# A change to a kernel

A Trainium2 kernel in raw Bass. Each change is traced through the code before it is run; then its result is given, and at the end why.

## The inputs

From the reference program:

~~~python
kernel_name = 'mk_lm_tower_d1_tok_ids768_r4_bd8a55'
~~~

The reference program's inputs, by name, type and shape:

~~~text
x: int32 [16, 128]
itok_BS_0_15: int32 [16, 128]
itok_BS_0_3: int32 [16, 128]
itok_BS_0_9999: int32 [16, 128]
itok_BS_0_2047: int32 [16, 128]
fside_BS_age_tau: float32 [16, 128]
fside_BS_delays_tau: float32 [16, 128]
L0_tok_word_table: float32 [8000, 192]
L0_tok_modalities_table: float32 [16, 192]
L0_tok_seg_table: float32 [4, 192]
L0_tok_npi_table: float32 [2500, 192]
L0_tok_posi_table: float32 [512, 192]
L0_tok_age_w: float32 [1, 191]
L0_tok_age_b: float32 [191]
L0_tok_age_w0: float32 [1, 1]
L0_tok_age_b0: float32 [1]
L0_tok_delay_w: float32 [1, 191]
L0_tok_delay_b: float32 [191]
L0_tok_delay_w0: float32 [1, 1]
L0_tok_delay_b0: float32 [1]
L0_tok_ln_gamma: float32 [192]
L0_tok_ln_beta: float32 [192]
L0_attn_qkv_w: float32 [576, 192]
L0_attn_qkv_b: float32 [576]
L0_attn_proj_w: float32 [192, 192]
L0_attn_proj_b: float32 [192]
L0_attn_q_norm_w: float32 [16]
L0_attn_k_norm_w: float32 [16]
L0_ffn_ln_w: float32 [192]
L0_ffn_w_router: float32 [192, 16]
L0_ffn_wi: float32 [16, 192, 768]
L0_ffn_wo: float32 [16, 768, 192]
~~~

## The kernel

This version passes the check below. Parts that the changes do not touch are left out, as marked.

~~~python
from contextlib import ExitStack
import concourse.bass as bass
from concourse import mybir
F32 = mybir.dt.float32
BF16 = mybir.dt.bfloat16
I32 = mybir.dt.int32
U32 = mybir.dt.uint32
ALU = mybir.AluOpType
ACT = mybir.ActivationFunctionType
AX = mybir.AxisListType.X
P = 128
NSEQ = 16
D = 192
HALF = D // 2
HEADS = 12
HD = D // HEADS
GROUPS = 3
CHUNKS = HEADS // GROUPS
HPAD = 32
NE = 16
CAP = 64
FF = 768
FC = FF // P
SLOTS = NSEQ * CAP
BT = P
SPLIT = SLOTS // BT
NLISTS = NE * SPLIT
D2 = D - P
WI2 = FF // 2
WI_COLS = FF + WI2
WO_COLS = FC * D
WCOL = WI_COLS + WO_COLS
REST = (slice(D2, P), slice(0, D2))
REST_D = (slice(P, D), slice(0, D2))
GW = GROUPS * HPAD
MODAL_V, SEG_V, WORD_V, NPI_V, POS_V = 16, 4, 8000, 2500, 512
T2V = D - 1
NPAIR = NSEQ // 2
NLATE = NSEQ * P // BT - 1
NTILE = NE + NLATE
NGROW = 6
ROW = 2 * D + 1
BIG = float(1 << 20)
RSQRT_BITS = 1597463007.0
ROUND = 12582912.0
TWO_PI = 6.283185307179586
TWO_PI_BELOW = 6.283185
LN_EPS, NORM_EPS, RMS_EPS = 1e-12, 1e-5, 1e-6
SHARED = 13188
ARENA_FIRST = 9
WCOL_SPARE = 2816
ARENA_SPARE = 384
WCOL_REST = 256
def tower_kernel(nc, t, out):
    assert SPLIT == 8 and NLATE == 15 and NTILE == 31
    ctx = ExitStack()
    with ctx:
        def sb(name, shape, dt=F32):
            return ctx.enter_context(nc.sbuf_tensor(name, shape, dt))
        sems = {}
        def sem(name):
            if name not in sems:
                sems[name] = ctx.enter_context(nc.semaphore("s_" + name))
            return sems[name]
# ... lines 65 to 67 left out
        def carver(ap, start, end):
            at = [start]
            def carve(cols):
                a = at[0]
                at[0] += cols
                assert at[0] <= end, (at[0], end)
                return ap[:, a:a + cols]
            return carve
        arena = carver(weights, ARENA_FIRST * WCOL + ARENA_SPARE, NE * WCOL)
        share_a = carver(shared, 0, SHARED)
# ... lines 78 to 93 left out
        nT = oT
        probsT = [share_a(HEADS * P) for _ in range(2)]
        wqkv = share_a(2 * 3 * D)[0:HALF + 1, :].rearrange("p (k f) -> p k f", k=2)
        wproj = share_a(2 * D)[0:HALF + 1, :].rearrange("p (k f) -> p k f", k=2)
        w_now = [share_b(WCOL) for _ in range(2)]
        grow_low = [share_b(ROW) for _ in range(2)]
        share_b(2 * WCOL - 2 * ROW)
        share_a(4 * WCOL - 4992 - HEADS * HPAD)
        row = [share_a(ROW) for _ in range(2)]
        h1 = [share_a(D) for _ in range(2)]
        x2 = [share_a(D) for _ in range(2)]
        o_sb = [share_a(D) for _ in range(2)]
        hid = share_b(FF)
        hidT = share_b(FC * P)
        res = [share_b(D) for _ in range(2)]
        gT = share_b(2 * P)
        grow = [share_b(ROW) for _ in range(NGROW - 2)] + grow_low
        ident = sb("ident", [P, P])
        identb = sb("identb", [P, 3, P], BF16)
        guard16 = [sb(f"guard16{u}", [P, GW], BF16) for u in range(2)]
        guardT = [sb(f"guardT{u}", [GW, P], BF16) for u in range(2)]
        wrout = sb("wrout", [HALF, 2, NE])
        vectors = sb("vectors", [P, 7, D])
        t2v_w, t2v_b = vectors[:, 0:2, :], vectors[:, 2:4, :]
        gamma_bc, beta_bc, lnw_bc = (vectors[:, k, :] for k in (4, 5, 6))
# ... lines 119 to 130 left out
        pair_small = sb("small", [P, 2, 160])
        small = [pair_small[:, u, :] for u in range(2)]
# ... lines 133 to 138 left out
        logit_all, firsts = (routing(NSEQ * NE) for _ in range(2))
# ... lines 140 to 158 left out
        psum = [ctx.enter_context(nc.psum_tensor(f"psum{u}", [P, 4, 512], F32)) for u in range(2)]
        psum_s = [psum[u][:, 0:3, :] for u in range(2)]
        psum_m = [psum[u][:, 3, :] for u in range(2)]
        def cols(tile, start, n):
            return tile[:, start:start + n]
        def both(start):
            return pair_small[:, :, start]
        STATS, MV, RSTD1, MV2, RSTD2, MV3, RSTD3, SSQ, RSTDN = 0, 8, 10, 12, 14, 16, 18, 20, 22
        NMR1, NMR2, NMR3, STATS3, RSUM, TOP, NEGTOP, EXPS, ZSUM, ONEH, SCR = 24, 25, 26, 28, 72, 84, 92, 93, 109, 110, 126
        TOPF, PRIO, BASE, KEEP, DEST, SPLITNO, RSTD3P = 144, 145, 146, 147, 148, 149, 150
        pair_dram = nc.dram_tensor("pair_rows", [MODAL_V * SEG_V, D], F32).ap()
        rows = nc.dram_tensor("token_rows", [NSEQ * P, ROW], F32).ap()
        lists = nc.dram_tensor("expert_lists", [BT * NLISTS, 1], I32).ap()
        def freed(eng, semaphore, value):
            if not isinstance(value, int) or value > 0:
                eng.wait_ge(semaphore, value)
        def seqs(i):
            return [(u, 2 * i + u) for u in range(2)]
        def odd_start(i):
            return isinstance(i, int) and i in (1, 3)
        def terms_of(i, u):
            return terms_odd[u] if odd_start(i) else terms[u]
        def terms_free(eng, i):
            freed(eng, sem("summed"), (0, 0, 2, 4, 6)[i] if isinstance(i, int) and i < 5 else 2 * i)
        def gathered(i, u):
            if odd_start(i):
                return sem(f"gathered_odd{u}"), 32 * (i + 1)
            return sem(f"gathered{u}"), 32 * (i + 2) if isinstance(i, int) and i < 5 else 64 * (i - 1)
        def live(i):
            return not isinstance(i, int) or 0 <= i < NPAIR
        def phase_a(eng, ahead, turn):
            for i in range(-ahead, 1):
                turn(i)
            with eng.Fori(1, NPAIR - ahead) as i:
                turn(i)
            for i in range(NPAIR - ahead, NPAIR):
                turn(i)
        def tokens_of(q):
            return list_sb[:, q:q + 1] if q < NE else blk_token[:, q - NE:q - NE + 1]
        def count_ps(b, u):
            n0, k = BATCHES[b]
            return psum_s[u][:, 0, 0:k * NE] if b else psum_m[u][:, NE:NE + k * NE]
        EARLY = 3
        FILL_A, FILL_B = 4, 4
        BATCHES = ((0, NSEQ - 4), (NSEQ - 4, 2), (NSEQ - 2, 2))
        assert ARENA_FIRST - EARLY == NPAIR - 2
        N_CONST = 6
        LG = 0
# ... lines 207 to 209 left out
            def load(name, dst, src):
                sp.dma_start(dst, src).then_inc(sem(name), 16)
# ... lines 212 to 226 left out
            def load_expert(e):
                loaded = sem(f"weights{e}")
                for b in range(2):
                    f = slice(b * WI2, (b + 1) * WI2)
                    sp.dma_start(w_by_expert[:, e, f], t["wi"][e][b * D2:b * D2 + P, f]).then_inc(loaded, 16)
                    sp.dma_start(w_by_expert[REST[b], e, FF:WI_COLS],
                                 t["wi"][e][REST_D[b], f]).then_inc(loaded, 16)
                sp.dma_start(w_by_expert[:, e, WI_COLS:WCOL].rearrange("p (k f) -> p k f", k=FC),
                             t["wo"][e].rearrange("(k p) f -> p k f", p=P)).then_inc(loaded, 16)
            def load_expert_at(e):
                at = e * WCOL
                for b in range(2):
                    f = slice(b * WI2, (b + 1) * WI2)
                    sp.dma_start(weights[:, bass.ds(at + b * WI2, WI2)],
                                 t["wi"][bass.ds(e, 1), b * D2:b * D2 + P, f].rearrange("o p f -> p (o f)")).then_inc(sem("weights"), 16)
                    sp.dma_start(weights[REST[b], bass.ds(at + FF, WI2)],
                                 t["wi"][bass.ds(e, 1), REST_D[b], f].rearrange("o p f -> p (o f)")).then_inc(sem("weights"), 16)
                sp.dma_start(weights[:, bass.ds(at + WI_COLS, WO_COLS)].rearrange("p (k f) -> p k f", k=FC),
                             t["wo"][bass.ds(e, 1), :, :].rearrange("o (k p) f -> p (o k) f", p=P)).then_inc(sem("weights"), 16)
            def store_and_load(i, experts):
                for u, n in seqs(i):
                    sp.wait_ge(sem("out0"), n + 1)
                    sp.dma_start(out[bass.ds(n * P, P), :], x2[u]).then_inc(sem("out_plain"), 16)
                    sp.dma_start(rows[bass.ds(n * P, P), :], row[u]).then_inc(sem("out_plain"), 16)
                for e in experts:
                    load_expert_at(e)
# ... lines 253 to 270 left out
            sp.wait_ge(sem("out_plain"), 32 * (NSEQ - 2))
            sp.wait_ge(sem("rows_last"), 32)
            sp.wait_ge(sem("out_last"), 32)
# ... lines 274 to 276 left out
        def _(pool):
# ... lines 278 to 280 left out
            def arrived(name, value):
                if isinstance(value, int):
                    pool.wait_ge(sem(name), value)
                else:
                    pool.wait_ge(sem(name), turn[name])
                    pool.reg_add(turn[name], turn[name], 1)
# ... lines 287 to 307 left out
            G = nc.gpsimd
# ... lines 309 to 323 left out
            def power(i, src, eps, made, done):
                pool.wait_ge(sem(made), 2 * i + 2)
                G.tensor_tensor(both(src[0]), both(src[0]), eps_of[:, eps, :], ALU.add).then_inc(sem(done + "_eps"), 1)
                pool.wait_ge(sem(done + "_eps"), i + 1)
                G.tensor_tensor(both(src[1]), both(src[0]), mhalf[:, :], ALU.pow).then_inc(sem(done), 1)
            def enlist(b, first, past):
                pool.wait_ge(sem("token_all"), 1)
                pool.wait_ge(sem("lists0"), 16)
                pool.wait_ge(sem("dest"), b + 1)
                for n in range(first, past):
                    G.indirect_dma_start(
                        out=lists, out_offset=bass.IndirectOffsetOnAxis(ap=slot_all[:, n:n + 1], axis=0),
                        in_=token_all[:, n:n + 1], in_offset=None, bounds_check=BT * NLISTS - 1, oob_is_err=False,
                    ).then_inc(sem("listed"), 16)
            def turn_pair(i):
                opening, opened = (isinstance(i, int) and i == k for k in (-3, -2))
                if live(i + 2) and not opened:
                    power(i + 2, (MV2 + 1, RSTD2), 1, "mv2", "rstd2")
                if live(i):
                    power(i, (SSQ, RSTDN), 2, "ssq", "rstdn")
                if live(i + 4):
                    gather_tables(i + 4, 0, 0)
                    gather_tables(i + 4, 1, 0)
                if live(i + 3) and not opening and not opened:
                    power(i + 3, (MV + 1, RSTD1), 0, "mv1", "rstd1")
                if live(i + 4):
                    gather_tables(i + 4, 0, 1)
                if opening:
                    power(0, (MV + 1, RSTD1), 0, "mv1", "rstd1")
                    power(0, (MV2 + 1, RSTD2), 1, "mv2", "rstd2")
                if live(i + 4):
                    gather_tables(i + 4, 1, 1)
                if opened:
                    power(1, (MV + 1, RSTD1), 0, "mv1", "rstd1")
                if isinstance(i, int) and i == NPAIR - 2:
                    enlist(0, 0, 8)
                if live(i + 1):
                    power(i + 1, (MV3 + 1, RSTD3), 1, "mv3", "rstd3")
                if isinstance(i, int) and i == NPAIR - 1:
                    enlist(0, 8, NSEQ - 4)
                    enlist(1, NSEQ - 4, NSEQ - 2)
                    enlist(2, NSEQ - 2, NSEQ)
            pool.wait_ge(sem("g"), 6)
            pool.wait_ge(sem("ids"), 2)
            phase_a(pool, 4, turn_pair)
            def gather_rows(q):
                if q >= NE:
                    pool.wait_ge(sem("blk_token"), q - NE + 1)
                G.indirect_dma_start(
                    out=grow[q % NGROW], out_offset=None, in_=rows,
                    in_offset=bass.IndirectOffsetOnAxis(ap=tokens_of(q), axis=0),
                ).then_inc(sem(f"rows{q % NGROW}"), 16)
            def scatter(q):
                pool.wait_ge(sem("res"), q + 1)
                G.indirect_dma_start(
                    out=out, out_offset=bass.IndirectOffsetOnAxis(ap=oidx[q % 2][:, :], axis=0),
                    in_=res[q % 2], in_offset=None, bounds_check=NSEQ * P - 1, oob_is_err=False,
                ).then_inc(sem(f"scattered{q % 2}"), 16)
            pool.wait_ge(sem("out_plain"), 32 * (NSEQ - 2))
            pool.wait_ge(sem("rows_last"), 32)
            pool.wait_ge(sem("lists_read"), 16)
            for q in range(NGROW - 1):
                gather_rows(q)
            pool.wait_ge(sem("out_last"), 32)
            for q in range(NTILE):
                if q + NGROW - 1 < NTILE:
# ... lines 390 to 392 left out
        def _(act):
            S = nc.scalar
            def normalize(dst, src, u, rstd, nmr):
                return S.activation(dst, src, ACT.Identity, scale=cols(small[u], rstd, 1), bias=cols(small[u], nmr, 1))
            def whole_turns(i, u):
                a = terms_of(i, u)[:, 4 * D:6 * D]
                act.wait_ge(sem("arg"), 4 * i + 2 * u + 2)
                freed(act, sem("sin"), 2 * i)
                S.activation(turns[u], a, ACT.Identity, bias=round_up[:, 0:1]).then_inc(sem("turn0"), 1)
            def sines(i, u):
                r = turns[u].rearrange("p (k d) -> p k d", k=2)
                a = terms_of(i, u)[:, 4 * D:6 * D].rearrange("p (k d) -> p k d", k=2)
                act.wait_ge(sem("reduced"), 2 * i + u + 1)
                S.activation(a[:, :, 0:T2V], r[:, :, 0:T2V], ACT.Sin, scale=-TWO_PI_BELOW).then_inc(sem("sin"), 1)
            def attn_in(i):
                for u, n in seqs(i):
                    act.wait_ge(sem("nmr2"), i + 1)
                    freed(act, sem("p_xT"), 2 * i)
                    normalize(xn[u], h_all[:, bass.ds((n + 1) * D - D, D)], u, RSTD2, NMR2).then_inc(sem("xn"), 1)
            def turn_x(i, u):
                act.wait_ge(sem("p_xT"), 2 * i + u + 1)
                S.copy(xT[u][0:HALF, :], psum_s[u][0:HALF, 2, 0:2 * P]).then_inc(sem("xT"), 1)
            def squared(i, u):
                act.wait_ge(sem("p_qkv"), 2 * i + u + 1)
                freed(act, sem("ssqk0"), 2 * i)
                S.activation(squares[u], psum_s[u][:, 0, 0:2 * D], ACT.Square).then_inc(sem("sq"), 1)
            def values(i, u):
                n = 2 * i + u
                act.wait_ge(sem("p_qkv"), n + 1)
                freed(act, sem("p_pv"), n - 1 if not isinstance(i, int) or i else 0)
                S.copy(v_aug[u].rearrange("p (h d) -> p h d", d=HPAD)[:, :, 0:HD],
                       psum_s[u][:, 1, 0:D].rearrange("p (h d) -> p h d", d=HD)).then_inc(sem("v"), 1)
            def copy_pv(i, u):
                act.wait_ge(sem("p_pv"), 2 * i + u + 1)
                S.copy(pvT[u], psum_m[u][:, 0:HEADS * HPAD]).then_inc(sem("pvT"), 1)
            def turn_qk(i, u):
                n = 2 * i + u
                act.wait_ge(sem("p_kT"), n + 1)
                S.copy(kT[u][0:GW, :], psum_s[u][0:GW, 2, :]).then_inc(sem("kT"), 1)
                act.wait_ge(sem("p_qT0"), n + 1)
                S.activation(qT[u][0:GW, :], psum_s[u][0:GW, 1, :], ACT.Copy, scale=qk_scale[0:GW, 0:1]).then_inc(sem("qT"), 1)
            def turn_guard(i, u):
                act.wait_ge(sem("p_guardT"), 2 * i + u + 1)
                S.activation(guardT[u][:, :], psum_m[u][0:GW, 2 * P:3 * P], ACT.Copy, scale=-1.0).then_inc(sem("guardT"), 1)
            def turn_n(i, u):
                act.wait_ge(sem("p_nT"), 2 * i + u + 1)
                S.copy(nT[u][0:HALF, :], psum_m[u][0:HALF, 2 * P:4 * P]).then_inc(sem("nT"), 1)
            def copy_logits(i):
                for u, n in seqs(i):
                    act.wait_ge(sem("p_logit"), n + 1)
                    S.copy(logit_all[:, bass.ds((n + 1) * NE - NE, NE)], psum_m[u][:, LG:LG + NE]).then_inc(sem("logits"), 1)
            def exp_logits(i):
                for u, n in seqs(i):
                    act.wait_ge(sem("negtop"), i + 1)
                    S.activation(cols(small[u], EXPS, NE), logit_all[:, bass.ds((n + 2) * NE - 2 * NE, NE)], ACT.Exp,
                                 bias=cols(small[u], NEGTOP, 1), accum_out=cols(small[u], ZSUM, 1)).then_inc(sem("zsum"), 1)
            def exp_scores(i, u):
                act.wait_ge(sem("p_sT"), 2 * i + u + 1)
                S.activation(probsT[u], psum_s[u].rearrange("p b c -> p (b c)"), ACT.Exp).then_inc(sem("probs"), 1)
            def turn_o(i, u):
                act.wait_ge(sem("p_oT"), 2 * i + u + 1)
                S.copy(oT[u][0:HALF, :], psum_m[u][0:HALF, 2 * P:4 * P]).then_inc(sem("oT"), 1)
            def third_norm(i):
                for u, n in seqs(i):
                    act.wait_ge(sem("rstd3p"), i + 1)
                    freed(act, sem("out_plain"), 64 * i)
                    normalize(x2[u], h1[u], u, RSTD3, NMR3).then_inc(sem("x2"), 1)
            def based(i):
                for u, n in seqs(i):
                    normalize(row[u][:, D:2 * D], h1[u], u, RSTD3P, NMR3).then_inc(sem("base"), 1)
            def row_square(i):
                for u, n in seqs(i):
                    act.wait_ge(sem("x2"), n + 1)
                    S.activation(o_sb[u], x2[u], ACT.Square, scale=D ** -0.5, accum_out=cols(small[u], SSQ, 1)).then_inc(sem("ssq"), 1)
            def turn_pair(i):
                if live(i + 2):
                    turn_x(i + 2, 1)
                opening = isinstance(i, int) and i == -3
                if live(i + 4) and not opening:
                    whole_turns(i + 4, 0)
                if live(i):
                    copy_logits(i)
                if live(i + 4) and not opening:
                    whole_turns(i + 4, 1)
                if live(i + 2):
                    squared(i + 2, 0)
                    squared(i + 2, 1)
                    values(i + 2, 0)
                if live(i):
                    based(i)
                if live(i + 2):
                    values(i + 2, 1)
                if live(i + 1):
                    copy_pv(i + 1, 0)
                    copy_pv(i + 1, 1)
                if live(i):
                    exp_logits(i)
                if live(i + 1):
                    turn_o(i + 1, 0)
                    turn_o(i + 1, 1)
                if live(i + 4) and not opening:
                    sines(i + 4, 0)
                if live(i + 2):
                    if isinstance(i, int) and i == -2:
                        act.wait_ge(sem("qk_scale"), 1)
                    turn_qk(i + 2, 0)
                if live(i + 4) and not opening:
                    sines(i + 4, 1)
                if isinstance(i, int) and i == -4:
                    for u in range(2):
                        whole_turns(1, u)
                    for u in range(2):
                        sines(1, u)
                if live(i + 2):
                    turn_qk(i + 2, 1)
                if live(i + 1):
                    third_norm(i + 1)
                    row_square(i + 1)
                if live(i + 3):
                    attn_in(i + 3)
                if live(i + 2):
                    turn_guard(i + 2, 0)
                    if isinstance(i, int) and i == -2:
                        act.wait_ge(sem("lists0"), 16)
                    exp_scores(i + 2, 0)
                    turn_guard(i + 2, 1)
                if live(i + 1):
                    turn_n(i + 1, 0)
                if live(i + 3):
                    turn_x(i + 3, 0)
                if live(i + 1):
                    turn_n(i + 1, 1)
                if live(i + 2):
                    exp_scores(i + 2, 1)
# ... lines 527 to 530 left out
            def turn_rows(q):
                act.wait_ge(sem("b_gT"), q + 1)
                S.copy(gT, psum[0][:, 2, 0:2 * P]).then_inc(sem("gT"), 1)
            def relu(q):
                act.wait_ge(sem("b_hid"), q + 1)
                S.activation(hid.rearrange("p (b c) -> p b c", b=2), hid_ps, ACT.Relu).then_inc(sem("hid"), 1)
            def turn_hid(q):
                act.wait_ge(sem("b_hidT"), q + 1)
                S.copy(hidT, hidT_ps).then_inc(sem("hidT"), 1)
            for u, n in seqs(NPAIR - 1):
                act.wait_ge(sem("base"), n + 1)
                act.wait_ge(sem("normed"), n + 1)
                act.wait_ge(sem("rp"), n + 1)
                act.dma_start(rows[n * P:(n + 1) * P, :], row[u]).then_inc(sem("rows_last"), 16)
            for u, n in seqs(NPAIR - 1):
                act.wait_ge(sem("out0"), n + 1)
                act.dma_start(out[n * P:(n + 1) * P, :], x2[u]).then_inc(sem("out_last"), 16)
            act.wait_ge(sem("rows_last"), 32)
            act.wait_ge(sem("out_last"), 32)
            turn_rows(0)
            relu(0)
            for q in range(NTILE):
                if q + 1 < NTILE:
# ... lines 554 to 558 left out
        def _(dve):
            V = nc.vector
            for u in range(2):
                for tile in (xT[u], oT[u]):
                    V.memset(tile[HALF:HALF + 1, :], 1.0).then_inc(sem("ones"), 1)
                V.memset(v_aug[u].rearrange("p (h d) -> p h d", d=HPAD)[:, :, HD:HD + 1], 1.0).then_inc(sem("ones"), 1)
                V.memset(v_aug[u].rearrange("p (h d) -> p h d", d=HPAD)[:, :, HD + 1:HPAD], 0.0).then_inc(sem("ones"), 1)
            V.memset(round_up[:, :], ROUND).then_inc(sem("rounds"), 1)
            V.memset(no_token, 0).then_inc(sem("zeroed"), 1)
# ... lines 568 to 574 left out
            for k, rows in tables:
                V.tensor_scalar(wrapped[:, k, :], rawid[:, k, :], 0.0, float(rows), ALU.is_lt, ALU.mult).then_inc(sem("wrap"), 1)
            for k, rows in tables:
                dve.wait_ge(sem("wrap"), k + 1)
# ... lines 579 to 595 left out
            def reduce_args(i):
                a = [terms_of(i, u)[:, 4 * D:6 * D].rearrange("p (k d) -> p k d", k=2) for u in range(2)]
                for u, n in seqs(i):
                    terms_free(dve, i)
                    dve.wait_ge(sem("in_turns"), 1)
                    for k in range(2):
                        V.scalar_tensor_tensor(a[u][:, k, :], t2v_w[:, k, :], tau[:, k, bass.ds(n, 1)], t2v_b[:, k, :],
                                               ALU.mult, ALU.add).then_inc(sem("arg"), 1)
            def reduce_args_on(i):
                a = [terms_of(i, u)[:, 4 * D:6 * D].rearrange("p (k d) -> p k d", k=2) for u in range(2)]
                r = [turns[u].rearrange("p (k d) -> p k d", k=2) for u in range(2)]
                for u, n in seqs(i):
                    x, y = a[u][:, :, 0:T2V], r[u][:, :, 0:T2V]
                    dve.wait_ge(sem("turn0"), n + 1)
                    V.scalar_tensor_tensor(y, y, -ROUND, x, ALU.add, ALU.subtract).then_inc(sem("reduced"), 1)
            def variance(i, src, source, stats_at, mv_at, tag):
                for u, n in seqs(i):
                    dve.wait_ge(sem("ident"), 7)
                    dve.wait_ge(sem(source), n + 1)
                    V.bn_stats(cols(small[u], stats_at, 6), src(u, n)).then_inc(sem("stats" + tag), 1)
                for u, n in seqs(i):
                    dve.wait_ge(sem("ident"), 7)
                    dve.wait_ge(sem("stats" + tag), n + 1)
                    V.bn_aggr(cols(small[u], mv_at, 2), cols(small[u], stats_at, 6)).then_inc(sem("mv" + tag), 1)
            def shift(i, mv_at, rstd_at, nmr_at, tag):
                dve.wait_ge(sem("rstd" + tag), i + 1)
                V.scalar_tensor_tensor(both(nmr_at), both(mv_at), -1.0, both(rstd_at),
                                       ALU.mult, ALU.mult).then_inc(sem("nmr" + tag), 1)
            def plus_one(i):
                V.tensor_scalar(both(RSTD3P), both(RSTD3), 1.0, None, ALU.add).then_inc(sem("rstd3p"), 1)
            def centre(i):
                for u, n in seqs(i):
                    h = h_of(u, n)
                    dve.wait_ge(sem("vectors"), 32)
                    dve.wait_ge(sem("mv1"), n + 1)
                    V.scalar_tensor_tensor(h, h, cols(small[u], MV, 1), gamma_bc, ALU.subtract, ALU.mult).then_inc(sem("centred"), 1)
            def scale_shift(i):
                for u, n in seqs(i):
                    h = h_of(u, n)
                    dve.wait_ge(sem("rstd1"), i + 1)
                    dve.wait_ge(sem("centred"), n + 1)
                    V.scalar_tensor_tensor(h, h, cols(small[u], RSTD1, 1), beta_bc, ALU.mult, ALU.add).then_inc(sem("h"), 1)
            def unrouted(i):
                for u, n in seqs(i):
                    dve.wait_ge(sem("base"), n + 1)
                    dve.wait_ge(sem("rp"), n + 1)
                    V.scalar_tensor_tensor(x2[u], row[u][:, 0:D], row[u][:, 2 * D:2 * D + 1], row[u][:, D:2 * D],
                                           ALU.mult, ALU.add).then_inc(sem("out0"), 1)
            def h_of(u, n):
                return h_all[:, bass.ds(n * D, D)]
            def sum_terms(i):
                parts = [terms_of(i, u) for u in range(2)]
                for u, n in seqs(i):
                    dve.wait_ge(sem("sin"), n + 1)
                    dve.wait_ge(*gathered(i, u))
                    V.tensor_tensor(parts[u][:, 0:3 * D], parts[u][:, 0:3 * D], parts[u][:, 3 * D:6 * D], ALU.add).then_inc(sem("added0"), 1)
                for u, n in seqs(i):
                    dve.wait_ge(sem("added0"), n + 1)
                    V.tensor_tensor(parts[u][:, 0:D], parts[u][:, 0:D], parts[u][:, D:2 * D], ALU.add).then_inc(sem("added1"), 1)
                for u, n in seqs(i):
                    dve.wait_ge(sem("added1"), n + 1)
                    V.tensor_tensor(h_of(u, n), parts[u][:, 0:D], parts[u][:, 2 * D:3 * D], ALU.add).then_inc(sem("summed"), 1)
# ... lines 658 to 667 left out
                def newton(step, ins):
                    ins.then_inc(sem("newton"), 1)
                    dve.wait_ge(sem("newton"), 7 * i + step)
# ... lines 671 to 677 left out
            def head_norm(i):
                dve.wait_ge(sem("newton"), 7 * i + 7)
                for u, n in seqs(i):
                    V.tensor_tensor(qk_pad[u].rearrange("p (h d) -> p h d", d=HPAD)[:, :, 0:HD],
                                    psum_s[u][:, 0, 0:2 * D].rearrange("p (h d) -> p h d", d=HD),
                                    rs_qk[:, u, :].unsqueeze(2).broadcast_to([P, 2 * HEADS, HD]), ALU.mult).then_inc(sem("qk"), 1)
            def guard(i, u):
                dve.wait_ge(sem("p_guard"), 2 * i + u + 1)
                V.tensor_reduce(guard16[u][:, :].rearrange("p (g c) -> p g c", c=HPAD)[:, :, 0:CHUNKS],
                                psum_s[u].rearrange("p g (c m) -> p g c m", m=P), AX,
                                ALU.max).then_inc(sem("guard"), 1)
            def attended(i, u):
                n = 2 * i + u
                pv = psum_m[u][:, 0:HEADS * HPAD].rearrange("p (h d) -> p h d", d=HPAD)
                dve.wait_ge(sem("p_pvback"), n + 1)
                freed(dve, sem("ssq"), 2 * i)
                V.reciprocal(cols(small[u], RSUM, HEADS), pv[:, :, HD]).then_inc(sem("rsum"), 1)
                dve.wait_ge(sem("rsum"), n + 1)
                V.tensor_tensor(o_sb[u].rearrange("p (h d) -> p h d", d=HD), pv[:, :, 0:HD],
                                cols(small[u], RSUM, HEADS).unsqueeze(2).broadcast_to([P, HEADS, HD]),
                                ALU.mult).then_inc(sem("o"), 1)
            def residual(i):
                for u, n in seqs(i):
                    dve.wait_ge(sem("p_y"), n + 1)
                    freed(dve, sem("base"), 2 * i)
                    V.tensor_tensor(h1[u], psum_m[u][:, 0:D], h_of(u, n), ALU.add).then_inc(sem("h1"), 1)
            def experts_in(i):
                for u, n in seqs(i):
                    dve.wait_ge(sem("rstdn"), i + 1)
                    freed(dve, sem("out_plain"), 64 * i)
                    V.scalar_tensor_tensor(row[u][:, 0:D], x2[u], cols(small[u], RSTDN, 1), lnw_bc,
                                           ALU.mult, ALU.mult).then_inc(sem("normed"), 1)
            def greatest(i):
                dve.wait_ge(sem("logits"), 2 * i + 2)
                V.tensor_reduce(top_all[:, bass.ds((i + 1) * 2 - 2, 2)],
                                logit_all[:, bass.ds((i + 1) * 2 * NE - 2 * NE, 2 * NE)].rearrange("p (n e) -> p n e", e=NE),
                                AX, ALU.max).then_inc(sem("top"), 1)
                dve.wait_ge(sem("top"), i + 1)
                V.tensor_scalar(both(NEGTOP), top_all[:, bass.ds((i + 2) * 2 - 4, 2)], -1.0, None, ALU.mult).then_inc(sem("negtop"), 1)
            def probability(i):
                for u, n in seqs(i):
                    dve.wait_ge(sem("zsum"), n + 1)
                    V.reciprocal(row[u][:, 2 * D:2 * D + 1], cols(small[u], ZSUM, 1)).then_inc(sem("rp"), 1)
            route_steps = [0]
            def routed(ins):
                route_steps[0] += 1
                ins.then_inc(sem("route"), 1)
                dve.wait_ge(sem("route"), route_steps[0])
            def choose(b):
# ... lines 727 to 852 left out
            def planned(ins):
                steps[0] += 1
                ins.then_inc(sem("plan"), 1)
                dve.wait_ge(sem("plan"), steps[0])
            dve.wait_ge(sem("total"), len(BATCHES))
            def total_over(v):
                return v.unsqueeze(1).broadcast_to([P, NLATE, NE])
# ... lines 860 to 883 left out
            def take_tokens(j):
                dve.wait_ge(sem("lists_read"), 16)
                col = dve.value_load(blk_list[0:1, j:j + 1], min_val=0, max_val=NLISTS - 1)
                V.tensor_copy(blk_token[:, j:j + 1], list_sb[:, bass.ds(col, 1)]).then_inc(sem("blk_token"), 1)
            def take_weights(q, part):
                lo, hi = ((0, WI_COLS), (WI_COLS, WCOL))[part]
                if q >= NE + 2:
                    dve.wait_ge(sem(("b_hid", "b_y")[part]), q - 1)
                V.tensor_copy(w_now[q % 2][:, lo:hi], weights[:, bass.ds(at + lo, hi - lo)]).then_inc(
                    sem(("wi_now", "wo_now")[part]), 1)
# ... lines 894 to 923 left out
        def _(pe):
            T = nc.tensor
            def halves(dst, src, done):
                T.transpose(dst(0), src[:, 0:HALF], ident[:, :])
                T.transpose(dst(1), src[:, HALF:D], ident[:, :]).then_inc(sem(done), 1)
            def over_d(dst, xt, w, start, width, bias):
                k1 = HALF + 1 if bias else HALF
                T.matmul(dst, xt[0:HALF, 0:P], w[0:HALF, 0, start:start + width], start=True, stop=False)
                return T.matmul(dst, xt[0:k1, P:2 * P], w[0:k1, 1, start:start + width], start=False, stop=True)
            def k_pad(u):
                return qk_pad[u][:, HEADS * HPAD:]
            def turn_x(i, u):
                pe.wait_ge(sem("xn"), 2 * i + u + 1)
                freed(pe, sem("probs"), 2 * i + u - 1)
                halves(lambda k: psum_s[u][0:HALF, 2, k * P:(k + 1) * P], xn[u], "p_xT")
            def qkv(i, u):
                pe.wait_ge(sem("xT"), 2 * i + u + 1)
                over_d(psum_s[u][:, 0, 0:2 * D], xT[u], wqkv, 0, 2 * D, True)
                over_d(psum_s[u][:, 1, 0:D], xT[u], wqkv, 2 * D, D, True).then_inc(sem("p_qkv"), 1)
            def turn_qk(i, u):
                n = 2 * i + u
                pe.wait_ge(sem("qk"), n + 1)
                for c in range(CHUNKS):
                    last = T.transpose(psum_s[u][0:GW, 2, c * P:(c + 1) * P], k_pad(u)[:, c * GW:(c + 1) * GW], ident[:, :])
                last.then_inc(sem("p_kT"), 1)
                pe.wait_ge(sem("v"), n + 1)
                for c in range(CHUNKS):
                    last = T.transpose(psum_s[u][0:GW, 1, c * P:(c + 1) * P], qk_pad[u][:, c * GW:(c + 1) * GW], ident[:, :])
                last.then_inc(sem("p_qT0"), 1)
            def guard_scores(i, u):
                n = 2 * i + u
                pe.wait_ge(sem("kT"), n + 1)
                pe.wait_ge(sem("qT"), n + 1)
                for h in range(HEADS):
                    c, g = divmod(h, GROUPS)
                    rows_ = slice(g * HPAD, (g + 1) * HPAD)
                    last = T.matmul(psum_s[u][:, g, c * P:(c + 1) * P], qT[u][rows_, c * P:(c + 1) * P],
                                    kT[u][rows_, c * P:(c + 1) * P], start=True, stop=True)
                last.then_inc(sem("p_guard"), 1)
            def turn_guard(i, u):
                pe.wait_ge(sem("guard"), 2 * i + u + 1)
                freed(pe, sem("h1"), 2 * i + u - 1 if not isinstance(i, int) or i else 0)
                freed(pe, sem("logits"), 2 * i + u - 3 if not isinstance(i, int) or i > 1 else 0)
                T.matmul(psum_m[u][0:GW, 2 * P:3 * P], guard16[u][:, :], identb[:, 2, :], start=True, stop=True).then_inc(sem("p_guardT"), 1)
            def scores_T(i, u):
                pe.wait_ge(sem("guard"), 2 * i + u + 1)
                for h in range(HEADS):
                    c, g = divmod(h, GROUPS)
                    rows_ = slice(g * HPAD, (g + 1) * HPAD)
                    T.matmul(psum_s[u][:, g, c * P:(c + 1) * P], kT[u][rows_, c * P:(c + 1) * P],
                             qT[u][rows_, c * P:(c + 1) * P], start=c == 0, stop=False)
            def subtract_guard(i, u):
                pe.wait_ge(sem("guardT"), 2 * i + u + 1)
                for h in range(HEADS):
                    c, g = divmod(h, GROUPS)
                    at, rows_ = g * HPAD + c, slice(g * HPAD, g * HPAD + CHUNKS)
                    last = T.matmul(psum_s[u][:, g, c * P:(c + 1) * P], identb[rows_, 2, at:at + 1].broadcast_to([CHUNKS, P]),
                                    guardT[u][rows_, :], start=False, stop=c == CHUNKS - 1)
                last.then_inc(sem("p_sT"), 1)
            def attend(i, u):
                pe.wait_ge(sem("probs"), 2 * i + u + 1)
                freed(pe, sem("logits"), 2 * i + u - 1 if not isinstance(i, int) or i else 0)
                for h in range(HEADS):
                    c, g = divmod(h, P // HPAD)
                    at = (h % GROUPS * CHUNKS + h // GROUPS) * P
                    last = T.matmul(psum_m[u][g * HPAD:(g + 1) * HPAD, c * P:(c + 1) * P], v_aug[u][:, h * HPAD:(h + 1) * HPAD],
                                    probsT[u][:, at:at + P], start=True, stop=True)
                last.then_inc(sem("p_pv"), 1)
            def turn_pv(i, u):
                pe.wait_ge(sem("pvT"), 2 * i + u + 1)
                for c in range(HEADS * HPAD // P):
                    last = T.transpose(psum_m[u][:, c * P:(c + 1) * P], pvT[u][:, c * P:(c + 1) * P], ident[:, :])
                last.then_inc(sem("p_pvback"), 1)
            def turn_o(i, u):
                pe.wait_ge(sem("o"), 2 * i + u + 1)
                halves(lambda k: psum_m[u][0:HALF, (2 + k) * P:(3 + k) * P], o_sb[u], "p_oT")
            def project(i, u):
                pe.wait_ge(sem("oT"), 2 * i + u + 1)
                over_d(psum_m[u][:, 0:D], oT[u], wproj, 0, D, True).then_inc(sem("p_y"), 1)
            def turn_n(i, u):
                pe.wait_ge(sem("normed"), 2 * i + u + 1)
                if isinstance(i, int):
                    pe.wait_ge(sem("guardT"), min(2 * i + u + 3, NSEQ))
                else:
                    pe.wait_ge(sem("guardT"), 2 * i + u + 3)
                halves(lambda k: psum_m[u][0:HALF, (2 + k) * P:(3 + k) * P], row[u], "p_nT")
            def logits(i, u):
                pe.wait_ge(sem("nT"), 2 * i + u + 1)
                over_d(psum_m[u][:, LG:LG + NE], nT[u], wrout, 0, NE, False).then_inc(sem("p_logit"), 1)
            def places(b):
                n0, k = BATCHES[b]
                pe.wait_ge(sem("oneh16"), b + 1)
                if b:
                    pe.wait_ge(sem("probs"), NSEQ)
                    freed(pe, sem("placed"), b)
                else:
                    pe.wait_ge(sem("h1"), n0 + k + 2)
                    pe.wait_ge(sem("logits"), n0 + k)
                chosen = onehot16[:, n0:n0 + k, :].rearrange("p n e -> p (n e)")
                for u in range(2):
                    last = T.matmul(count_ps(b, u), identb[:, u, :], chosen, start=True, stop=True)
                last.then_inc(sem("p_prio"), 1)
            def keep_busy(dst, width, times):
                for _ in range(times):
                    T.matmul(dst, ident[:, :], ident[:, 0:width], start=True, stop=True)
            def turn_pair(i):
                if isinstance(i, int) and i == NPAIR - 2:
                    places(0)
                    pe.wait_ge(sem("placed"), 1)
                if live(i + 1):
                    if live(i):
                        pe.wait_ge(sem("h1"), 2 * i + 1)
                        freed(pe, sem("logits"), 2 * i - 1)
                        keep_busy(psum_m[0][:, D:D + P], P, FILL_A)
# ... lines 1038 to 1056 left out
                if live(i + 1):
                    subtract_guard(i + 1, 1)
                if live(i + 2):
                    qkv(i + 2, 0)
                    if not opening:
                        turn_x(i + 2, 1)
                if live(i):
                    logits(i, 0)
                    logits(i, 1)
                if live(i + 2):
                    qkv(i + 2, 1)
                if opening:
                    keep_busy(psum_m[0][:, D:D + P], P, 14)
                if isinstance(i, int) and i == NPAIR - 1:
                    places(2)
                if live(i + 1):
                    attend(i + 1, 0)
                    attend(i + 1, 1)
                    turn_pv(i + 1, 0)
                    turn_pv(i + 1, 1)
                    turn_o(i + 1, 0)
                    turn_o(i + 1, 1)
                    project(i + 1, 0)
                    project(i + 1, 1)
                if isinstance(i, int) and i == NPAIR - 2:
                    places(1)
                if live(i + 2):
                    if live(i + 1):
                        keep_busy(psum_s[0][:, 2, 0:P], P, FILL_B)
                    turn_qk(i + 2, 0)
                    turn_qk(i + 2, 1)
                    guard_scores(i + 2, 0)
                    guard_scores(i + 2, 1)
            pe.wait_ge(sem("ident"), 7)
            pe.wait_ge(sem("ones"), 8)
            pe.wait_ge(sem("const"), 16 * N_CONST)
            phase_a(pe, 2, turn_pair)
            hid_ps = psum[0][:, 0:2, 0:WI2]
            hidT_ps = psum[1][:, 0:2, :].rearrange("p b c -> p (b c)")[:, 0:FC * P]
            def w_of(q):
                return w_by_expert[:, q, :] if q < NE else w_now[q % 2]
            def turn_rows(q):
                pe.wait_ge(sem(f"rows{q % NGROW}"), 16 * (q // NGROW + 1))
                g, to = grow[q % NGROW], psum[0][:, 2, :]
                T.transpose(to[:, 0:P], g[:, 0:P], ident[:, :])
                T.transpose(to[:, P:2 * P], g[:, D2:D], ident[:, :]).then_inc(sem("b_gT"), 1)
# ... lines 1103 to 1117 left out
            def turn_hid(q):
                pe.wait_ge(sem("hid"), q + 1)
                for c in range(FC):
                    last = T.transpose(hidT_ps[:, c * P:(c + 1) * P], hid[:, c * P:(c + 1) * P], ident[:, :])
                last.then_inc(sem("b_hidT"), 1)
            def output(q):
                pe.wait_ge(sem("hidT"), q + 1)
                if q >= NE:
                    pe.wait_ge(sem("wo_now"), q - NE + 1)
                freed(pe, sem("res"), q - 1)
                w = w_of(q)
                for c in range(FC):
                    last = T.matmul(psum[q % 2][:, 3, 0:D], hidT[:, c * P:(c + 1) * P],
                                    w[:, WI_COLS + c * D:WI_COLS + (c + 1) * D], start=c == 0, stop=c == FC - 1)
                last.then_inc(sem("b_y"), 1)
# ... lines 1133 to 1143 left out
def kernel(**inputs):
# ... lines 1145 to 1173 left out
    t = {k[3:]: nc.dram_tensor(k, v.shape, mybir.dt.from_np(v.dtype), kind="ExternalInput").ap()
         for k, v in arrays.items()}
    out = nc.dram_tensor("tower_out", [NSEQ * P, D], F32, kind="ExternalOutput").ap()
# ... lines 1177 to 1180 left out
~~~

## The check

Each version is built for the chip and then run in the instruction-level simulator with its race detector on. The run must end, and the outputs must be finite and agree with the reference within bounds. A version can fail by a data race, a semaphore race, a deadlock, NaN or inf, wrong values, a read of memory that it has not written, or a refusal by the build. The simulator fills memory that was never written with NaN and refuses most reads of bytes that still belong to an earlier tile.

## Change 1, to the kernel above

~~~diff
--- before.py
+++ after.py
@@ -103,6 +103,11 @@
         h1 = [share_a(D) for _ in range(2)]
         x2 = [share_a(D) for _ in range(2)]
         o_sb = [share_a(D) for _ in range(2)]
+        x2_last = [share_a(D)]
+        share_a(62)
+        row_last = [share_a(ROW) for _ in range(2)]
+        share_a(2 * ROW)
+        x2_last.append(share_a(D))
         hid = share_b(FF)
         hidT = share_b(FC * P)
         res = [share_b(D) for _ in range(2)]
@@ -178,6 +183,12 @@
             return isinstance(i, int) and i in (1, 3)
         def terms_of(i, u):
             return terms_odd[u] if odd_start(i) else terms[u]
+        def final(i):
+            return isinstance(i, int) and i == NPAIR - 1
+        def row_of(i, u):
+            return row_last[u] if final(i) else row[u]
+        def x2_of(i, u):
+            return x2_last[u] if final(i) else x2[u]
         def terms_free(eng, i):
             freed(eng, sem("summed"), (0, 0, 2, 4, 6)[i] if isinstance(i, int) and i < 5 else 2 * i)
         def gathered(i, u):
@@ -195,6 +206,10 @@
                 turn(i)
         def tokens_of(q):
             return list_sb[:, q:q + 1] if q < NE else blk_token[:, q - NE:q - NE + 1]
+        def logit_ps(i, u):
+            if isinstance(i, int) and i == NPAIR - 2:
+                return psum_s[0][:, u, 0:NE]
+            return psum_m[u][:, LG:LG + NE]
         def count_ps(b, u):
             n0, k = BATCHES[b]
             return psum_s[u][:, 0, 0:k * NE] if b else psum_m[u][:, NE:NE + k * NE]
@@ -356,9 +371,11 @@
                 if opened:
                     power(1, (MV + 1, RSTD1), 0, "mv1", "rstd1")
                 if isinstance(i, int) and i == NPAIR - 2:
-                    enlist(0, 0, 8)
+                    enlist(0, 0, 6)
                 if live(i + 1):
                     power(i + 1, (MV3 + 1, RSTD3), 1, "mv3", "rstd3")
+                if isinstance(i, int) and i == NPAIR - 2:
+                    enlist(0, 6, 8)
                 if isinstance(i, int) and i == NPAIR - 1:
                     enlist(0, 8, NSEQ - 4)
                     enlist(1, NSEQ - 4, NSEQ - 2)
@@ -440,7 +457,7 @@
             def copy_logits(i):
                 for u, n in seqs(i):
                     act.wait_ge(sem("p_logit"), n + 1)
-                    S.copy(logit_all[:, bass.ds((n + 1) * NE - NE, NE)], psum_m[u][:, LG:LG + NE]).then_inc(sem("logits"), 1)
+                    S.copy(logit_all[:, bass.ds((n + 1) * NE - NE, NE)], logit_ps(i, u)).then_inc(sem("logits"), 1)
             def exp_logits(i):
                 for u, n in seqs(i):
                     act.wait_ge(sem("negtop"), i + 1)
@@ -455,21 +472,25 @@
             def third_norm(i):
                 for u, n in seqs(i):
                     act.wait_ge(sem("rstd3p"), i + 1)
-                    freed(act, sem("out_plain"), 64 * i)
-                    normalize(x2[u], h1[u], u, RSTD3, NMR3).then_inc(sem("x2"), 1)
+                    if not final(i):
+                        freed(act, sem("out_plain"), 64 * i)
+                    normalize(x2_of(i, u), h1[u], u, RSTD3, NMR3).then_inc(sem("x2"), 1)
             def based(i):
                 for u, n in seqs(i):
-                    normalize(row[u][:, D:2 * D], h1[u], u, RSTD3P, NMR3).then_inc(sem("base"), 1)
+                    normalize(row_of(i, u)[:, D:2 * D], h1[u], u, RSTD3P, NMR3).then_inc(sem("base"), 1)
             def row_square(i):
                 for u, n in seqs(i):
                     act.wait_ge(sem("x2"), n + 1)
-                    S.activation(o_sb[u], x2[u], ACT.Square, scale=D ** -0.5, accum_out=cols(small[u], SSQ, 1)).then_inc(sem("ssq"), 1)
+                    S.activation(o_sb[u], x2_of(i, u), ACT.Square, scale=D ** -0.5, accum_out=cols(small[u], SSQ, 1)).then_inc(sem("ssq"), 1)
             def turn_pair(i):
                 if live(i + 2):
                     turn_x(i + 2, 1)
                 opening = isinstance(i, int) and i == -3
                 if live(i + 4) and not opening:
                     whole_turns(i + 4, 0)
+                ending = isinstance(i, int) and i == NPAIR - 2
+                if ending:
+                    copy_pv(NPAIR - 1, 0)
                 if live(i):
                     copy_logits(i)
                 if live(i + 4) and not opening:
@@ -478,15 +499,18 @@
                     squared(i + 2, 0)
                     squared(i + 2, 1)
                     values(i + 2, 0)
-                if live(i):
+                if live(i) and not ending:
                     based(i)
                 if live(i + 2):
                     values(i + 2, 1)
                 if live(i + 1):
-                    copy_pv(i + 1, 0)
+                    if not ending:
+                        copy_pv(i + 1, 0)
                     copy_pv(i + 1, 1)
                 if live(i):
                     exp_logits(i)
+                if ending:
+                    based(i)
                 if live(i + 1):
                     turn_o(i + 1, 0)
                     turn_o(i + 1, 1)
@@ -541,10 +565,10 @@
                 act.wait_ge(sem("base"), n + 1)
                 act.wait_ge(sem("normed"), n + 1)
                 act.wait_ge(sem("rp"), n + 1)
-                act.dma_start(rows[n * P:(n + 1) * P, :], row[u]).then_inc(sem("rows_last"), 16)
+                act.dma_start(rows[n * P:(n + 1) * P, :], row_last[u]).then_inc(sem("rows_last"), 16)
             for u, n in seqs(NPAIR - 1):
                 act.wait_ge(sem("out0"), n + 1)
-                act.dma_start(out[n * P:(n + 1) * P, :], x2[u]).then_inc(sem("out_last"), 16)
+                act.dma_start(out[n * P:(n + 1) * P, :], x2_last[u]).then_inc(sem("out_last"), 16)
             act.wait_ge(sem("rows_last"), 32)
             act.wait_ge(sem("out_last"), 32)
             turn_rows(0)
@@ -639,7 +663,8 @@
                 for u, n in seqs(i):
                     dve.wait_ge(sem("base"), n + 1)
                     dve.wait_ge(sem("rp"), n + 1)
-                    V.scalar_tensor_tensor(x2[u], row[u][:, 0:D], row[u][:, 2 * D:2 * D + 1], row[u][:, D:2 * D],
+                    own = row_of(i, u)
+                    V.scalar_tensor_tensor(x2_of(i, u), own[:, 0:D], own[:, 2 * D:2 * D + 1], own[:, D:2 * D],
                                            ALU.mult, ALU.add).then_inc(sem("out0"), 1)
             def h_of(u, n):
                 return h_all[:, bass.ds(n * D, D)]
@@ -704,8 +729,9 @@
             def experts_in(i):
                 for u, n in seqs(i):
                     dve.wait_ge(sem("rstdn"), i + 1)
-                    freed(dve, sem("out_plain"), 64 * i)
-                    V.scalar_tensor_tensor(row[u][:, 0:D], x2[u], cols(small[u], RSTDN, 1), lnw_bc,
+                    if not final(i):
+                        freed(dve, sem("out_plain"), 64 * i)
+                    V.scalar_tensor_tensor(row_of(i, u)[:, 0:D], x2_of(i, u), cols(small[u], RSTDN, 1), lnw_bc,
                                            ALU.mult, ALU.mult).then_inc(sem("normed"), 1)
             def greatest(i):
                 dve.wait_ge(sem("logits"), 2 * i + 2)
@@ -717,7 +743,7 @@
             def probability(i):
                 for u, n in seqs(i):
                     dve.wait_ge(sem("zsum"), n + 1)
-                    V.reciprocal(row[u][:, 2 * D:2 * D + 1], cols(small[u], ZSUM, 1)).then_inc(sem("rp"), 1)
+                    V.reciprocal(row_of(i, u)[:, 2 * D:2 * D + 1], cols(small[u], ZSUM, 1)).then_inc(sem("rp"), 1)
             route_steps = [0]
             def routed(ins):
                 route_steps[0] += 1
@@ -982,7 +1008,10 @@
                 last.then_inc(sem("p_sT"), 1)
             def attend(i, u):
                 pe.wait_ge(sem("probs"), 2 * i + u + 1)
-                freed(pe, sem("logits"), 2 * i + u - 1 if not isinstance(i, int) or i else 0)
+                if final(i):
+                    pe.wait_ge(sem("logits"), 2 * i - 2)
+                else:
+                    freed(pe, sem("logits"), 2 * i + u - 1 if not isinstance(i, int) or i else 0)
                 for h in range(HEADS):
                     c, g = divmod(h, P // HPAD)
                     at = (h % GROUPS * CHUNKS + h // GROUPS) * P
@@ -1006,10 +1035,10 @@
                     pe.wait_ge(sem("guardT"), min(2 * i + u + 3, NSEQ))
                 else:
                     pe.wait_ge(sem("guardT"), 2 * i + u + 3)
-                halves(lambda k: psum_m[u][0:HALF, (2 + k) * P:(3 + k) * P], row[u], "p_nT")
+                halves(lambda k: psum_m[u][0:HALF, (2 + k) * P:(3 + k) * P], row_of(i, u), "p_nT")
             def logits(i, u):
                 pe.wait_ge(sem("nT"), 2 * i + u + 1)
-                over_d(psum_m[u][:, LG:LG + NE], nT[u], wrout, 0, NE, False).then_inc(sem("p_logit"), 1)
+                over_d(logit_ps(i, u), nT[u], wrout, 0, NE, False).then_inc(sem("p_logit"), 1)
             def places(b):
                 n0, k = BATCHES[b]
                 pe.wait_ge(sem("oneh16"), b + 1)
@@ -1028,7 +1057,6 @@
                     T.matmul(dst, ident[:, :], ident[:, 0:width], start=True, stop=True)
             def turn_pair(i):
                 if isinstance(i, int) and i == NPAIR - 2:
-                    places(0)
                     pe.wait_ge(sem("placed"), 1)
                 if live(i + 1):
                     if live(i):
@@ -1060,6 +1088,9 @@
                     qkv(i + 2, 0)
                     if not opening:
                         turn_x(i + 2, 1)
+                ending = isinstance(i, int) and i == NPAIR - 2
+                if ending:
+                    attend(NPAIR - 1, 0)
                 if live(i):
                     logits(i, 0)
                     logits(i, 1)
@@ -1070,7 +1101,8 @@
                 if isinstance(i, int) and i == NPAIR - 1:
                     places(2)
                 if live(i + 1):
-                    attend(i + 1, 0)
+                    if not ending:
+                        attend(i + 1, 0)
                     attend(i + 1, 1)
                     turn_pv(i + 1, 0)
                     turn_pv(i + 1, 1)
@@ -1083,6 +1115,8 @@
                 if live(i + 2):
                     if live(i + 1):
                         keep_busy(psum_s[0][:, 2, 0:P], P, FILL_B)
+                    if isinstance(i, int) and i == NPAIR - 3:
+                        places(0)
                     turn_qk(i + 2, 0)
                     turn_qk(i + 2, 1)
                     guard_scores(i + 2, 0)
@@ -1090,7 +1124,7 @@
             pe.wait_ge(sem("ident"), 7)
             pe.wait_ge(sem("ones"), 8)
             pe.wait_ge(sem("const"), 16 * N_CONST)
-            phase_a(pe, 2, turn_pair)
+            phase_a(pe, 3, turn_pair)
             hid_ps = psum[0][:, 0:2, 0:WI2]
             hidT_ps = psum[1][:, 0:2, :].rearrange("p b c -> p (b c)")[:, 0:FC * P]
             def w_of(q):
~~~

### Trace

1. Hunks, in order.
 - Carving: new `x2_last`, `row_last` in `shared`, with spacers of 62 and `2 * ROW` columns.
 - Helpers `final`, `row_of`, `x2_of` (pair 7 gets its own buffers); `logit_ps` puts pair 6's logits in `psum_s[0]`, banks 0 and 1.
 - Pool: `enlist(0, 0, 8)` is split around `power(7, mv3)`.
 - ACT: `copy_logits` uses `logit_ps`; `third_norm`, `based`, `row_square` use the new names; pair 7 drops `out_plain`. In turn 6 `copy_pv(7, 0)` comes first and `based(6)` follows `exp_logits(6)`. The two tail DMAs read `*_last`.
 - DVE: `unrouted`, `experts_in`, `probability` use the new names.
 - PE: `attend` of pair 7 waits `logits >= 12`; `attend(7, 0)` moves before `logits(6, *)`; `places(0)` moves to turn 5; `phase_a(pe, 3, ...)`.

2. Space. WCOL = 1152 + 1152 = 2304. The big spacer brings `share_a` to 4 * 2304 = 9216. Then `row` ends at 9986, `h1` at 10370, `x2` at 10754, `o_sb` at 11138, `x2_last[0]` at 11330, the spacer at 11392, `row_last` at 12162, the spacer at 12932, and `x2_last[1]` at 13124. The limit is 13188, so the carver's assert holds.

3. What do these bytes alias? The printed `share_b` carves, if they start at 0, give `hid` 9216 to 9984, `hidT` to 10752, `res` to 11136, `gT` to 11392, `grow[0]` to 11777, `grow[1]` to 12162, `grow[2..3]` to 12932. So `row_last` is exactly `grow[0]` and `grow[1]`, and `x2_last[0]` lies in `gT`. ACT waits `out_last >= 32` before `turn_rows(0)` writes `gT`, which closes that part.

4. Is `row_last` free when `gather_rows(0)` writes it? Pool waits `out_plain`, `rows_last >= 32` and `lists_read`. `rows_last` covers the store. But `unrouted(7)` on DVE also reads `row_last`, signals `out0`, and reaches Pool only through `out_last`, which is awaited after the five gathers. Only `lists_read`, fed through `dest`, could order it, and then only if DVE issues `unrouted(7)` before the last `dest`. The DVE `turn_pair` is left out, so this stays open.

5. PE loop bounds. Turns -3 to 0 unrolled, Fori 1 to 4, then 5, 6, 7. Turn -3 has no live printed block (`live(-1)`, `live(-2)`, `live(-3)` are false). Turn 5 is now an integer, so `i == NPAIR - 3` fires.

6. `places(0)` in turn 5 waits `h1 >= 14`, `logits >= 12` and `oneh16 >= 1`. `project(6, *)` and `logits(5, *)` are earlier in that turn, so the first two can be met. Its target, `psum_m[u]` columns 16 to 208, is covered by `h1 >= 14`; turn 6 opens with `placed >= 1`. Whether DVE reaches `choose(0)` before it needs `p_qT0` or `p_guard` of pair 7 is in omitted lines, so no deadlock can be claimed.

7. `logit_ps(6, u)` writes `psum_s[0]` banks 0 and 1. The last reader there is ACT's `exp_scores(7, 0)`, the fifteenth `probs` increment. `attend(7, 0)` precedes `logits(6, 0)` on PE and waits `probs >= 15`. `places(1)` later reuses bank 0, but its `oneh16 >= 2` concerns sequences 12 and 13, whose logits must have been copied first. This move holds.

8. ACT turn 6: `copy_pv(7, 0)` needs `p_pv >= 15`. PE gives it after `probs >= 15` (ACT turn 5) and `logits >= 12` (ACT turn 5). No cycle. `based(6)` after `exp_logits(6)` delays `base`; `exp_logits(6)` needs `negtop >= 7`, which needs `logits >= 14`. PE needs nothing of `base` for `logits(6, *)`. No cycle shows in the printed lines.

9. Now the moved `attend(7, 0)`. It writes `psum_m[0][g * 32 : (g+1) * 32, c * 128 : (c+1) * 128]` for c = 0, 1, 2: columns 0 to 384 of bank 3 on all partitions. Who used columns 256 to 384 just before? PE's `turn_n(6, 0)` writes `psum_m[0][0:96, 256:512]` with `p_nT` = 13, and ACT's `turn_n(6, 0)` copies that range into `nT[0]`, giving `nT` = 13.

10. Which wait orders that ACT read before `attend(7, 0)`? In the old code it was `logits >= 2*7 + 0 - 1 = 13`: the thirteenth logits copy follows `p_logit` 13, which follows PE's `nT >= 13`. In addition, `logits(6, 0)` came earlier on PE with `nT >= 13`. The new code waits `logits >= 12`, only pair 5, and places `logits(6, 0)` after the attend. Both orderings are gone.

11. Does `probs >= 15` cover it? ACT's turn 5 issues `turn_guard(7, 0)`, `exp_scores(7, 0)`, `turn_guard(7, 1)`, `turn_n(6, 0)`, `turn_n(6, 1)`, `exp_scores(7, 1)` (`turn_x` is not live). The fifteenth `probs` is signalled before the `nT` copy is issued. It does not cover it.

12. Does `guardT` cover it? `subtract_guard(7, 1)` waits `guardT >= 16`, from `turn_guard(7, 1)`, which also stands before `turn_n(6, 0)` on ACT. No. PE's own `turn_n(6, 1)` waits `normed >= 14` and `guardT >= 16`, neither dependent on the copy. Some of PE's turn is left out, but every printed helper it can call there lacks an `nT` wait; only `logits` has one.

13. Consequence: after `p_nT` 13 ACT copies 256 columns of bank 3 while PE may go through `subtract_guard(7, 1)` into `attend(7, 0)` and write the same bank and columns. Under the Trainium skill's PSUM page, a TensorE write beside a ScalarE read in one bank and quadrant is a collision, and it must be guarded by semaphore. The overwritten `nT` would also corrupt pair 6's logits. `attend(7, 1)` is safe, since `logits(6, 1)` waits `nT >= 14` ahead of it.

14. Weighing: the copy in step 11 and the writes in step 9 touch the same PSUM bytes with no semaphore between them in the printed lines, and a detector working from ordering should find this whatever the timing. The `row_last` and `grow` overlap of step 4 is a second, later possibility of the same kind. The unseen DVE order leaves a small chance of deadlock at `places(0)`. A data race in turn 6 is the forecast.

Verdict before the run: it fails with a data race (chance of passing: 22 in 100).

### Result

The version failed with a data race.

~~~text
PsumBankConflict: PSUM bank conflict (core 0): PE WRITE(psum0) and the earlier Activation READ(psum0) both use PSUM bank 3, partitions 0-31, and nothing orders them: the earlier instruction is Activation instruction #264 and engine PE is only synchronized with Activation instructions through #263.
Prior Instruction I-1402 : ACT TensorCopy wait:S[s_p_nT]>=13 out=[dt.float32@weights_set+36352:[[36864, 96], [1, 256]]] in=[dt.float32@psum0_set+1792:[[2048, 96], [1, 256]]]  update:S[s_nT]++1
Current Instruction I-4696 :  PE Matmult wait:S[s_logits]>=12 out=[dt.float32@psum0_set+1536:[[2048, 32], [1, 128]]] in=[dt.float32@shared_set+768:[[13188, 128], [1, 128]], dt.float32@weights_set+32512:[[36864, 128], [1, 32]]] start_tensor_calc=True stop_tensor_calc=True tile_size=(128, 32) tile_position=(0, 0) 
~~~

## Trying a fix

Steps 9 to 13 found it: PE I-4696, `attend(7, 0)`, waits only `s_logits` >= 12, while ACT I-1402, `turn_n(6, 0)`, reads bank 3 and makes `nT` 13. The attend needs `nT >= 13`. Step 4's `row_last` gap lacks an `out0` wait.

~~~diff
--- before.py
+++ after.py
@@ -400,4 +400,5 @@
             pool.wait_ge(sem("rows_last"), 32)
             pool.wait_ge(sem("lists_read"), 16)
+            pool.wait_ge(sem("out0"), NSEQ)
             for q in range(NGROW - 1):
                 gather_rows(q)
@@ -1011,4 +1012,5 @@
                 if final(i):
                     pe.wait_ge(sem("logits"), 2 * i - 2)
+                    pe.wait_ge(sem("nT"), 2 * i + u - 1)
                 else:
                     freed(pe, sem("logits"), 2 * i + u - 1 if not isinstance(i, int) or i else 0)
~~~

For pair 7 the new wait asks `nT` 13 and 14, the copies out of bank 3. ACT issues `turn_n(6, 0)` in turn 5, ahead of `copy_pv(7, 0)`, which waits for this attend, and `logits(6, 0)` needed `nT` 13 directly afterwards anyway, so no cycle arises. Pool's wait for all 16 `out0` increments puts `unrouted(7)` before the gathers into `grow[0]` and `grow[1]`; ACT needs them before `turn_rows(0)` too. Unprinted DVE order around `choose(0)` and possible hidden faults remain the risk. Chance of passing: 76 in 100.

The patched version passed the check.

The pass confirms the `nT` wait, which cures the collision; the patched version was not run on a chip. "waits only `s_logits` >= 12" is inexact: `attend` also has `pe.wait_ge(sem("probs"), 2 * i + u + 1)`. The `out0` wait guesses at left-out DVE lines and no run tested it alone. It may be surplus order. The moved attend stays.

## Why change 1 failed

The deciding rule, one PSUM bank and quadrant shared by two engines without order, is in the Trainium skill's PSUM page. By that page an overlap in time raises `PSUM_COLLISION` and mostly gives the reader wrong data, so the results on a chip can be wrong.

Before the change, the higher `logits` count and the place of `logits(6, 0)` ahead of the attend both ordered the copy. The first matmul shares no columns with it; sharing the bank and a quadrant is enough. The later c = 2 writes also overlap its columns.

The trace in hindsight. Steps 9 to 12 decided it. The message bears out step 12's reading that no left-out line of the PE turn orders the copy.

Step 6 rested on left-out DVE lines; the patched version keeps `places(0)` in turn 5 and passes, so that deadlock doubt closes.

Step 4's second suspicion, `row_last` at 11392 to 12162 lying on `grow[0]` and `grow[1]`, recounts correctly under the trace's assumption that `share_b` starts at 0. Whether it races in the failing version was not run separately: the patched version keeps the placement and adds the `out0` wait, so its pass does not tell whether the left-out DVE order was already enough.

To carry over. When a PSUM write is moved ahead of another block on its queue or its wait is lowered, list the waits that are lost and check every other engine's reads and writes in the same bank and quadrants, not just in the same columns, against the waits that remain.
